# A change to a kernel

A Trainium2 kernel in raw Bass. Each change is traced through the code before it is run; then its result is given, and at the end why.

## The inputs

From the reference program:

~~~python
kernel_name = 'mk_conv_preact_d2_conv_nhwc384_r4_81de7d'
_drawn_inputs = setup_inputs
def setup_inputs(seed: int=0):
    np.random.seed(seed)
    _w = jnp.asarray
    def _rec_inputs():
        import jax
        import jax.numpy as jnp
        _gk = jax.random.key(seed)
        x = -0.0001476 + 0.9999 * jax.random.normal(jax.random.fold_in(_gk, 1), (32, 56, 56, 96), jnp.float32)
        return x
    x = _rec_inputs()
    def _L0_conv_setup():
        import jax, jax.numpy as jnp
        import numpy as np
        B, H, W, C = (32, 56, 56, 96)
        HEADS, K, PAD, STRIDE = (12, 3, 1, 2)
        KK = K * K
        key = jax.random.key(seed)
        ks = jax.random.split(key, 5)
        x = jax.random.normal(ks[0], (B, H, W, C), jnp.float32)
        W_v = jax.random.normal(ks[1], (C, C), jnp.float32) / np.float32(np.sqrt(C))
        W_a = jax.random.normal(ks[2], (C, KK * KK * HEADS), jnp.float32) / np.float32(np.sqrt(C))
        b_a = jnp.zeros((KK * KK * HEADS,), jnp.float32)
        W_o = jax.random.normal(ks[3], (C, C), jnp.float32) / np.float32(np.sqrt(C))
        b_o = jnp.zeros((C,), jnp.float32)
        return {'x': x, 'W_v': W_v, 'W_a': W_a, 'b_a': b_a, 'W_o': W_o, 'b_o': b_o}
    _L0_conv_all = _L0_conv_setup()
    _L0_conv_in = {k: v for k, v in _L0_conv_all.items() if k in ('W_v', 'W_a', 'b_a', 'W_o', 'b_o')}
    del _L0_conv_all
    def _L1_conv_setup():
        import jax, jax.numpy as jnp
        import numpy as np
        from jax import lax
        key = jax.random.key(seed)
        k1, k2 = jax.random.split(key)
        x = jax.random.normal(k1, (16, 28, 28, 96), dtype=jnp.float32)
        w = jax.random.normal(k2, (3, 3, 96, 1), dtype=jnp.float32)
        return {'x': x, 'w': w}
    _L1_conv_all = _L1_conv_setup()
    _L1_conv_in = {k: v for k, v in _L1_conv_all.items() if k in ('w',)}
    del _L1_conv_all
    return {'x': x, 'L0_conv_W_v': _L0_conv_in['W_v'], 'L0_conv_W_a': _L0_conv_in['W_a'], 'L0_conv_b_a': _L0_conv_in['b_a'], 'L0_conv_W_o': _L0_conv_in['W_o'], 'L0_conv_b_o': _L0_conv_in['b_o'], 'L1_conv_w': _L1_conv_in['w']}
def setup_inputs(seed=0):
    import zlib
    import numpy as np
    out = dict(_drawn_inputs(seed))
    spreads = {'L0_conv_b_a': (0.0, 0.58), 'L0_conv_b_o': (0.0, 0.1)}
    factors = {}
    for name, (base, spread) in spreads.items():
        noise = np.random.default_rng([zlib.crc32(name.encode()), seed]).standard_normal(out[name].shape)
        drawn = base * np.exp(spread * noise) if base else spread * noise
        out[name] = jnp.asarray(drawn.astype(out[name].dtype))
    for name, factor in factors.items():
        out[name] = (out[name] * factor).astype(out[name].dtype)
    return out
~~~

## The kernel

This version passes the check below. Parts that the changes do not touch are left out, as marked.

~~~python
import concourse.bass as bass
from concourse import mybir
from contextlib import ExitStack
BATCH, SIDE, CH = 32, 56, 96
HEADS, DIM, TAPS = 12, 8, 3
GROUP = 3
WIN = SIDE // 2
GRID = WIN + 1
PIX = SIDE * SIDE
PAD_P = SIDE + 2
PAD_V = SIDE + 3
TP, TT = 112, PIX // 112
HALF = WIN // 2
UNIT = HALF * WIN
ROWS = (HALF + 1, HALF)
PIX0 = (0, SIDE // 2 - 1)
PIXN = (SIDE // 2 + 2, SIDE // 2 + 1)
V_ROWS = 2 * (HALF - 1) + 5
KK = TAPS * TAPS
QN = KK * HEADS
PN = TAPS * HEADS
CHUNK = 448
SCALE = float(DIM) ** -0.5
AXIS = {
    0: [(0, [(0, 1, 0)]), (1, [(0, 1, 1)]), (2, [(0, 1, 2)])],
    1: [(0, [(0, 2, 0)]), (1, [(0, 2, 1)]), (2, [(0, 2, 2), (1, 0, 0)]), (3, [(1, 0, 1)]), (4, [(1, 0, 2)])],
}
CLASSES = [(1, 1), (1, 0), (0, 1), (0, 0)]
# ... lines 29 to 56 stand in the diff
        def sb(name, shape, dt=F32):
            return ctx.enter_context(nc.sbuf_tensor(name, shape, dt))
        def sem(name):
# ... lines 60 to 66 stand in the diff
        ba = sb("ba", [QN, KK])
        bo = sb("bo", [CH, 1])
        wc = sb("wc", [CH, KK])
        sg = sb("sg", [CH, KK])
        sg2 = sb("sg2", [CH, KK])
        half_neg = sb("half_neg", [CH, 1])
        eps = sb("eps", [CH, 1])
        tok_in = sb("tok_in", [TP, TT, CH])
        tok_out = sb("tok_out", [TP, TT, CH])
        X0 = sb("X0", [CH, PIX])
        XN = sb("XN", [CH, PIXN[0], SIDE])
        X1 = sb("X1", [CH, SIDE, SIDE])
        ACC = sb("ACC", [CH, SIDE, SIDE])
        XP = sb("XP", [CH, PAD_P, PAD_P])
        VAL = [sb(f"VAL{h}", [CH, V_ROWS, PAD_V]) for h in range(2)]
        pc = sb("pc", [CH, PIXN[0], WIN])
# ... lines 83 to 90 stand in the diff
        nmean = sb("nmean", [CH, 2])
        dev = sb("dev", [CH, 2])
        dev2 = sb("dev2", [CH, 2])
        gvar = sb("gvar", [CH, 2])
        gve = sb("gve", [CH, 2])
        rstd = sb("rstd", [CH, 2])
        shift = sb("shift", [CH, 2])
        bc = [ctx.enter_context(nc.psum_tensor(f"bc{b}", [128, 2, 512], F32)) for b in range(2)]
        acc = [ctx.enter_context(nc.psum_tensor(f"acc{b}", [128, 512], F32)) for b in range(2)]
        side = [ctx.enter_context(nc.psum_tensor(f"side{b}", [128, 512], F32)) for b in range(2)]
        weights_in = sem("weights_in")
        weights_up = sem("weights_up")
        pads_zero = sem("pads_zero")
        bcast_full = sem("bcast_full")
        prod_ready = sem("prod_ready")
        summed = sem("summed")
        y_added = sem("y_added")
        side_full = sem("side_full")
        side_read = sem("side_read")
        xn_ready = sem("xn_ready")
# ... lines 111 to 121 stand in the diff
        acc_init = sem("acc_init")
        x1_init = sem("x1_init")
        xp_ready = sem("xp_ready")
        tapped = sem("tapped")
# ... lines 126 to 143 stand in the diff
            if kind == V and which == 1:
                return s2
            if kind == OUT or (kind in (GA, GB) and which == 2):
                return cv
            return s1
        def until(eng, sm, value):
            if not isinstance(value, int) or value > 0:
                eng.wait_ge(sm, value)
        def skip(eng, sm, n=1):
            eng.drain().then_inc(sm, n)
# ... lines 154 to 157 left out
                body(i, True, True, True)
            body(BATCH - 1, False, True, True)
            body(BATCH, False, False, True)
        block = ctx.enter_context(nc.Block())
        @block.sync
        def _(sp):
            for dst, src in ((idn[:, :], ident), (grp[:, :], group), (wv[:, :], W_v), (wo[:, :], W_o),
# ... lines 165 to 171 stand in the diff
            sp.dma_start(wc[:, :], w_conv).then_inc(weights_in, 16)
# ... lines 173 to 180 stand in the diff
            def body(i, s1, s2, cv):
                if s1:
                    until(sp, side_full, use_done(i - 1, IN, 0, 6))
                    sp.dma_start(tok_in[:, :, :], x_v[i + 1]).then_inc(x_in, 16)
                if s2:
                    restack(i, 1)
                if s1:
                    restack(i, 0)
                if cv:
                    until(sp, side_read, use_done(i, OUT, 0, 6))
                    sp.dma_start(out_v[i - 1], tok_out[:, :, :]).then_inc(y_out, 16)
            steps(sp, body)
            sp.wait_ge(y_out, 16 * (BATCH + 1))
        @block.gpsimd
        def _(pool):
            nc.gpsimd.memset(half_neg[:, :], -0.5).then_inc(pads_zero, 1)
            nc.gpsimd.memset(eps[:, :], 1e-5).then_inc(pads_zero, 1)
            nc.gpsimd.memset(XP[:, :, :], 0.0).then_inc(pads_zero, 1)
# ... lines 199 to 205 stand in the diff
                n = 0 if h == 0 else 2
                until(pool, xn_ready, upto(2, i, h + 1))
                until(pool, pool_step, upto(4, i, n))
                r0 = 2 * (HALF if h else 0) - PIX0[h]
                nr = 2 * ROWS[h]
                xv = XN[:, r0:r0 + nr, :].rearrange("c r (w two) -> c r w two", two=2)
                nc.gpsimd.tensor_tensor(pc[:, 0:nr, :], xv[:, :, :, 0], xv[:, :, :, 1],
                                        ALU.add).then_inc(pool_step, 1)
                until(pool, pool_step, upto(4, i, n + 1))
                until(pool, side_full, use_done(i, LOG, 0, KK - 1) if h else use_done(i - 1, LOG, 1, KK - 1))
# ... lines 216 to 228 stand in the diff
                until(pool, side_read, use_done(i, GB, 2 if g else 1, 0))
                nc.gpsimd.tensor_tensor(gve[:, c], eps[:, :], gvar[:, c], ALU.subtract).then_inc(gn_scale, 1)
                until(pool, gn_scale, upto(6, i, n + 1))
                nc.gpsimd.tensor_tensor(rstd[:, c], gve[:, c], half_neg[:, :], ALU.pow).then_inc(gn_scale, 1)
# ... lines 233 to 254 stand in the diff
            act.wait_ge(weights_in, 16 * N_W)
            act.wait_ge(pads_zero, N_PADS)
            def read_use(i, n, kind, which, k):
                bank = side[n % 2]
                until(act, side_full, upto(N_USES, i, n + 1))
                if kind == V:
                    h = which
                    r0, r1 = V_CUTS[h][k], V_CUTS[h][k + 1]
                    if k == 0:
                        until(act, prod_ready, upto(BODY, i, 0 if h else SLOTS))
                    top_row = 1 - h
                    ins = nc.scalar.activation(
                        VAL[h][:, top_row + r0:top_row + r1, 1:1 + SIDE],
# ... lines 268 to 275 stand in the diff
                    if k == 0:
                        until(act, x1_init, upto(1, i, 1))
                    ins = nc.scalar.activation(X0t[:, 4 * k:4 * k + 4, :],
                                               bank[0:CH, 0:4 * TP].rearrange("c (t p) -> c t p", t=4), ACT.Identity)
                elif kind == OUT:
                    if k == 0:
                        act.wait_ge(y_out, 16 * i)
                    ins = nc.scalar.activation(tok_out[:, 4 * k:4 * k + 4, :],
                                               bank[0:TP, 0:4 * CH].rearrange("p (t c) -> p t c", t=4), ACT.Identity)
                else:
                    g = which - 1
# ... lines 287 to 309 stand in the diff
                until(act, pool_step, upto(4, i, 2 * h))
                until(act, side_read, use_done(i, V, 1 - h, 3))
                rows = slice(PIX0[h], PIX0[h] + PIXN[h])
                nc.scalar.activation(XN[:, 0:PIXN[h], :], X0i[:, rows, :], ACT.Identity,
                                     bias=shift[:, 0:1], scale=rstd[:, 0:1]).then_inc(xn_ready, 1)
            def start_acc(i):
                until(act, y_added, upto(8, i, 0))
                nc.scalar.activation(ACC[:, :, :], X1[:, :, :], ACT.Identity).then_inc(acc_init, 1)
            def start_x1(i):
                until(act, acc_init, upto(1, i, 1))
                until(act, side_read, use_done(i - 1, IN, 0, 6))
                nc.scalar.activation(X1[:, :, :], X0i, ACT.Identity, bias=bo[:, 0:1]).then_inc(x1_init, 1)
            def rimmed(i):
                until(act, gn_scale, upto(6, i, 3))
# ... lines 324 to 332 stand in the diff
                            if use_on(kind, which, s1, s2, cv):
# ... lines 334 to 353 stand in the diff
            dve.wait_ge(weights_in, 16 * N_W)
# ... lines 355 to 361 stand in the diff
            nc.vector.tensor_scalar(sg2[:, :], wc[:, :], 0.0, None, ALU.is_lt).then_inc(weights_up, 1)
            dve.wait_ge(weights_up, 5)
            nc.vector.tensor_tensor(sg[:, :], sg[:, :], sg2[:, :], ALU.subtract).then_inc(weights_up, 1)
            dve.wait_ge(weights_up, 6)
            nc.vector.tensor_tensor(sg[:, :], sg[:, :], wc[:, :], ALU.subtract).then_inc(weights_up, 1)
            dve.wait_ge(weights_up, 7)
            nc.vector.tensor_tensor(sg[:, :], sg[:, :], wc[:, :], ALU.add).then_inc(weights_up, 1)
            dve.wait_ge(weights_up, 8)
            dve.wait_ge(pads_zero, N_PADS)
            def product(i, g):
                h, s = divmod(g, SLOTS)
                if s == 0:
                    until(dve, side_read, use_done(i, V, 1, 3) if h else use_done(i - 1, V, 0, 3))
                (_, r0, c0, _), (_, r1, c1, _) = TERMS[2 * s:2 * s + 2]
                v0 = VAL[h][:, r0:r0 + 2 * HALF - 1:2, c0:c0 + 2 * WIN - 1:2]
                v = bass.AP(v0.tensor, v0.offset, [v0.ap[0], [(r1 - r0) * PAD_V + c1 - c0, 2], *v0.ap[1:]])
                until(dve, bcast_full, upto(BODY, i, g + 1))
                until(dve, summed, upto(BODY, i, g + 1 - PRODUCTS))
                b = bc[g % 2][0:CH, :, 0:UNIT].rearrange("c a (i j) -> c a i j", j=WIN)
                nc.vector.tensor_tensor(prod[:, g % PRODUCTS, :, :].rearrange("c a (i j) -> c a i j", j=WIN),
                                        b, v, ALU.mult).then_inc(prod_ready, 1)
            def add_class(i, h, c):
                until(dve, summed, upto(BODY, i, h * SLOTS + LAST[c] + 1))
                if h == 0 and c == 0:
                    until(dve, x1_init, upto(1, i, 1))
                pr, pq = CLASSES[c]
                r0 = 2 * HALF * h + pr
# ... lines 389 to 493 stand in the diff
            pe.wait_ge(weights_in, 16 * N_W)
            pe.wait_ge(weights_up, 2)
            pe.wait_ge(pads_zero, N_PADS)
            def fill_use(i, n, kind, which, k):
                bank = side[n % 2]
                until(pe, side_read, upto(N_USES, i, n - 1))
                if kind == V:
                    h = which
                    r0, r1 = V_CUTS[h][k], V_CUTS[h][k + 1]
                    if k == 0:
                        until(pe, xn_ready, upto(2, i, 0) if h else upto(2, i, 1))
                    last = nc.tensor.matmul(bank[0:CH, 0:(r1 - r0) * SIDE], wv[:, :], XN[:, r0:r1, :],
                                            start=True, stop=True)
                elif kind == LOG:
                    h = which
                    if k == 0:
                        until(pe, pool_step, upto(4, i, 2 * h + 2))
                    last = nc.tensor.matmul(bank[0:QN, 0:ROWS[h] * WIN], wa[:, k, :, :],
                                            pooled[:, 0:ROWS[h], :], start=True, stop=True)
                elif kind == IN:
                    if k == 0:
                        until(pe, x_in, 16 * (i + 2))
                    for t in range(4):
# ... lines 517 to 536 stand in the diff
                    for n, ((si, qi, ki), (sj, qj, kj)) in enumerate(who):
                        last = nc.tensor.matmul(
                            bc[g % 2][0:CH, a, 0:UNIT], sel[:, qj, :],
                            stack[h][:, qi, ki * TAPS + kj, si:si + HALF, sj:sj + WIN],
                            start=(n == 0), stop=(n == len(who) - 1))
# ... lines 542 to 556 stand in the diff
                    h, s = divmod(g, SLOTS)
                    if s2:
                        broadcast(i, g)
                        if g >= LAG:
                            add_up(i, g - LAG)
                    elif s1 and s == 0:
                        skip(pe, bcast_full, SLOTS)
                        skip(pe, summed, SLOTS)
                    if g < LAG and cv:
                        add_up(i - 1, BODY + g - LAG)
                    for n, (at, kind, which, k) in enumerate(USES):
                        if at == g:
                            if use_on(kind, which, s1, s2, cv):
                                fill_use(i, n, kind, which, k)
                            else:
                                skip(pe, side_full)
            steps(pe, body)
_INS = ["x", "L0_conv_W_v", "L0_conv_W_a", "L0_conv_b_a", "L0_conv_W_o", "L0_conv_b_o", "L1_conv_w"]
def kernel(**inputs):
    import numpy as np
    from concourse import bacc
    from concourse.bass_utils import run_bass_kernel_spmd
# ... lines 579 to 587 stand in the diff
        arrays["in_" + name] = np.ascontiguousarray(inputs[name])
    arrays["in_L1_conv_w"] = np.ascontiguousarray(np.asarray(inputs["L1_conv_w"]).reshape(KK, CH).T)
    arrays["ident"], arrays["group"], arrays["select"] = ident, group, select
    for name, a in arrays.items():
        args.append(nc.dram_tensor(name, a.shape, mybir.dt.from_np(a.dtype), kind="ExternalInput").ap())
    args.append(nc.dram_tensor("out", (BATCH, SIDE, SIDE, CH), mybir.dt.float32, kind="ExternalOutput").ap())
    build_program(nc, *args)
    r = run_bass_kernel_spmd(nc, [arrays], core_ids=[0])
    return r.results[0]["out"]
~~~

## The check

Each version is built for the chip and then run in the instruction-level simulator with its race detector on. The run must end, and the outputs must be finite and agree with the reference within bounds. A version can fail by a data race, a semaphore race, a deadlock, NaN or inf, wrong values, a read of memory that it has not written, or a refusal by the build. The simulator fills memory that was never written with NaN and refuses most reads of bytes that still belong to an earlier tile.

## Change 1, to the kernel above

~~~diff
--- before.py
+++ after.py
@@ -29,28 +29,46 @@
 TERMS = [(c, rv, cv, [(r, q) for r in rows for q in cols])
          for c, (pr, pc) in enumerate(CLASSES) for rv, rows in AXIS[pr] for cv, cols in AXIS[pc]]
 SLOTS = len(TERMS) // 2
+NOT_PRE = (0, 4, 14, 24, 30, 31)
 LAST = [max(n for n, t in enumerate(TERMS) if t[0] == c) // 2 for c in range(4)]
 BODY = 2 * SLOTS
-LAG = 2
+LAG = 3
 PRODUCTS = 4
 V_CUTS = ((0, 8, 16, 23, 30), (0, 8, 15, 22, 29))
+PARTS = 2
+PART_UP = 4096.0
+PRE = [s for s in range(SLOTS) if TERMS[2 * s][0] == TERMS[2 * s + 1][0] and s not in NOT_PRE]
 V, LOG, IN, OUT, GA, GB = "values", "logits", "in", "out", "mean", "var"
 USES = sorted(
-    [(0 + k, V, 1, k) for k in range(4)] + [(8, GA, 2, 0), (10, GB, 2, 0)]
-    + [(7 + k, IN, 0, k) for k in range(7)] + [(16, GA, 1, 0), (17, GB, 1, 0)]
-    + [(22 + k, LOG, 0, k) for k in range(KK)]
+    [(0 + k, V, 1, k) for k in range(4)] + [(9, GA, 2, 0), (11, GB, 2, 0)]
+    + [(7 + k, IN, 0, k) for k in range(7)] + [(17, GA, 1, 0), (18, GB, 1, 0)]
+    + [(23 + k, LOG, 0, k) for k in range(KK)]
     + [(SLOTS + k, V, 0, k) for k in range(4)]
-    + [(52 + k // 2, OUT, 0, k) for k in range(7)]
-    + [(SLOTS + 22 + k, LOG, 1, k) for k in range(KK)], key=lambda u: u[0])
+    + [(57 + k, OUT, 0, k) for k in range(7)]
+    + [(SLOTS + 23 + k, LOG, 1, k) for k in range(KK)], key=lambda u: u[0])
 N_USES = len(USES)
 assert N_USES % 2 == 0
+MAX, SUB, SUM, INV = "max", "subtract", "sum", "invert"
+SOFT = sorted([(base + at, what, h, n) for base, h in ((0, 1), (SLOTS, 0)) for what, ats in (
+    (MAX, (0, 1, 2, 3)), (SUB, (4, 5, 6)), (SUM, (8, 9, 10, 11)), (INV, (10, 11, 12, 13)))
+    for n, at in enumerate(ats)], key=lambda p: p[0])
+MUL, LOW = "multiply", "low"
+FINE = [(MUL, 0), (MUL, 1), (MUL, 2), (MUL, 3), (MUL, 4), (MUL, 5), (LOW, 0), (LOW, 1), (LOW, 2),
+        (MUL, 6), (MUL, 7), (MUL, 8), (LOW, 3), (LOW, 4), (LOW, 5), (LOW, 6), (LOW, 7), (LOW, 8)]
+FINE_AT = [14 + n * 13 // 18 for n in range(18)]
+def soft_no(what, h, n):
+    return next(m for m, p in enumerate(SOFT) if p[1:] == (what, h, n)) + 1
+def pre_no(g):
+    h, s = divmod(g, SLOTS)
+    return h * len(PRE) + PRE.index(s) + 1
 def use_no(kind, which, k):
     return next(n for n, u in enumerate(USES) if u[1:] == (kind, which, k))
-TAP_SLOTS = [11, 12, 18, 19, 24, 25, 27, 28, 35, 36, 40, 41, 43, 44, 46, 47, 49, 50]
+TAP_SLOTS = sorted(list(range(13, 32)) + [34, 38, 42, 45] + list(range(46, 57)) + [50, 54])
+assert len(TAP_SLOTS) == 36
 def upto(per_body, i, n):
     return (i + 1) * per_body + n
 def build_program(nc, x, W_v, W_a, b_a, W_o, b_o, w_conv, ident, group, select, out):
-    F32, BF16 = mybir.dt.float32, mybir.dt.bfloat16
+    F32, F16 = mybir.dt.float32, mybir.dt.float16
     ALU, ACT, AX = mybir.AluOpType, mybir.ActivationFunctionType, mybir.AxisListType
     ctx = ExitStack()
     with ctx:
@@ -60,7 +78,7 @@
             return ctx.enter_context(nc.semaphore(name))
         idn = sb("idn", [TP, TP])
         grp = sb("grp", [CH, CH])
-        sel = sb("sel", [3 * PN, TAPS, CH], BF16)
+        sel = sb("sel", [PARTS * PN, TAPS, CH], F16)
         wv = sb("wv", [CH, CH])
         wo = sb("wo", [CH, CH])
         wa = sb("wa", [CH, KK, KK, HEADS])
@@ -83,8 +101,8 @@
         pooled = sb("pooled", [CH, ROWS[0], WIN])
         att = sb("att", [QN, KK * ROWS[0] * WIN])
         top = sb("top", [QN, ROWS[0] * WIN])
-        parts = [sb(f"part{p}", [QN, KK, ROWS[0], GRID], BF16) for p in range(3)]
-        stack = [sb(f"stack{h}", [3 * PN, TAPS, KK, HALF + 1, GRID], BF16) for h in range(2)]
+        parts = [sb(f"part{p}", [QN, KK, ROWS[0], GRID], F16) for p in range(PARTS)]
+        stack = [sb(f"stack{h}", [PARTS * PN, TAPS, KK, HALF + 1, GRID], F16) for h in range(2)]
         prod = sb("prod", [CH, PRODUCTS, 2, UNIT])
         stats = sb("stats", [CH, 2, 7, 6])
         mv = sb("mv", [CH, 2, 2])
@@ -111,11 +129,13 @@
         pool_step = sem("pool_step")
         soft_step = sem("soft_step")
         exp_done = sem("exp_done")
+        inv_up = sem("inv_up")
+        scaled = sem("scaled")
         hi_done = sem("hi_done")
-        rest_done = sem("rest_done")
-        mid_done = sem("mid_done")
         lo_done = sem("lo_done")
+        pre_added = sem("pre_added")
         stacked = [sem(f"stacked{h}") for h in range(2)]
+        gn_chunk = sem("gn_chunk")
         gn_stat = sem("gn_stat")
         gn_dev = sem("gn_dev")
         gn_scale = sem("gn_scale")
@@ -126,18 +146,19 @@
         x_in = sem("x_in")
         y_out = sem("y_out")
         N_W = 8 + KK
-        N_PADS = 10
+        N_PADS = 9
         x_v = x.rearrange("b h w c -> b (h w) c").rearrange("b (p t) c -> b p t c", t=TT)
         out_v = out.rearrange("b h w c -> b (h w) c").rearrange("b (p t) c -> b p t c", t=TT)
-        soft_order = ["sub1", "sum1", "inv1", "mul1", "max0", "sub0", "sum0", "inv0", "mul0", "max1"]
         X0t = X0[:, :].rearrange("c (p t) -> c t p", t=TT)
         ACCf = ACC[:, :, :].rearrange("c h w -> c (h w)")
         ACCt = ACCf.rearrange("c (p t) -> c t p", t=TT)
         X0i = X0[:, :].rearrange("c (h w) -> c h w", w=SIDE)
         def a4(h):
             return att[:, 0:KK * ROWS[h] * WIN].rearrange("r (k i j) -> r k i j", k=KK, j=WIN)
-        def soft(i, name):
-            return upto(10, i, soft_order.index(name) + 1)
+        def soft_done(i, what, h, n):
+            return upto(len(SOFT), i, soft_no(what, h, n))
+        def turn(h):
+            return 0 if h else 1
         def use_done(i, kind, which, k):
             return upto(N_USES, i, use_no(kind, which, k) + 1)
         def use_on(kind, which, s1, s2, cv):
@@ -165,7 +186,7 @@
                              (bo[:, :], b_o.rearrange("(c o) -> c o", o=1)),
                              (tok_out[0:CH, 0:11, :].rearrange("c a b -> c (a b)")[:, 0:KK * QN], W_a)):
                 sp.dma_start(dst, src).then_inc(weights_in, 16)
-            sp.dma_start(tok_in[0:3 * PN, 0:TAPS, :], select).then_inc(weights_in, 16)
+            sp.dma_start(tok_in[0:PARTS * PN, 0:TAPS, :], select).then_inc(weights_in, 16)
             ba_v = b_a.rearrange("(n q k) -> q n k", n=HEADS, q=KK)
             for q in range(KK):
                 sp.dma_start(ba[q * HEADS:(q + 1) * HEADS, :], ba_v[q]).then_inc(weights_in, 16)
@@ -173,8 +194,8 @@
             sp.sem_inc(y_out, 16)
             sp.wait_ge(weights_up, 2)
             def restack(i, h):
-                for p, ready in enumerate((hi_done, mid_done, lo_done)):
-                    until(sp, ready, upto(2, i, 1 if h else 2))
+                for p, (ready, n) in enumerate(((hi_done, 3), (lo_done, KK))):
+                    until(sp, ready, upto(2 * n, i, n * (turn(h) + 1)))
                     for q in range(TAPS):
                         sp.dma_start(stack[h][p * PN:(p + 1) * PN, q, :, 0:ROWS[h], :],
                                      parts[p][q * PN:(q + 1) * PN, :, 0:ROWS[h], :]).then_inc(stacked[h], 16)
@@ -199,7 +220,7 @@
             for h in range(2):
                 nc.gpsimd.memset(VAL[h][:, :, :], 0.0).then_inc(pads_zero, 1)
                 nc.gpsimd.memset(stack[h][:, :, :, :, :], 0.0).then_inc(pads_zero, 1)
-            for p in range(3):
+            for p in range(PARTS):
                 nc.gpsimd.memset(parts[p][:, :, :, :], 0.0).then_inc(pads_zero, 1)
             pool.wait_ge(pads_zero, N_PADS)
             def pooling(i, h):
@@ -216,13 +237,23 @@
                 pv = pc[:, 0:nr, :].rearrange("c (r two) w -> c r two w", two=2)
                 nc.gpsimd.tensor_tensor(pooled[:, 0:ROWS[h], :], pv[:, :, 0, :], pv[:, :, 1, :],
                                         ALU.add).then_inc(pool_step, 1)
-            def split(i, h, first):
-                n = 1 if first else 2
-                av, hi, mid, lo = a4(h), *(p[:, :, 0:ROWS[h], 0:WIN] for p in parts)
-                until(pool, hi_done, upto(2, i, n))
-                nc.gpsimd.tensor_tensor(av, av, hi, ALU.subtract).then_inc(rest_done, 1)
-                until(pool, mid_done, upto(2, i, n))
-                nc.gpsimd.tensor_tensor(lo, av, mid, ALU.subtract).then_inc(lo_done, 1)
+            def fine(i, h, what, k):
+                n = ROWS[h] * WIN
+                m = KK * turn(h)
+                if what == MUL:
+                    until(pool, inv_up, upto(2, i, turn(h) + 1))
+                    a = att[:, k * n:(k + 1) * n]
+                    nc.gpsimd.tensor_tensor(a, a, top[:, 0:n], ALU.mult).then_inc(scaled, 1)
+                else:
+                    until(pool, hi_done, upto(6, i, 3 * turn(h) + k // 3 + 1))
+                    if k == 0:
+                        until(pool, stacked[1 - h], 96 * (i + 1))
+                    nc.gpsimd.tensor_tensor(parts[1][:, k, 0:ROWS[h], 0:WIN], a4(h)[:, k], parts[0][:, k, 0:ROWS[h], 0:WIN],
+                                            ALU.subtract).then_inc(lo_done, 1)
+            def pre_add(i, g):
+                until(pool, prod_ready, upto(BODY, i, g + 1))
+                p = prod[:, g % PRODUCTS, :, :]
+                nc.gpsimd.tensor_tensor(p[:, 0, :], p[:, 0, :], p[:, 1, :], ALU.add).then_inc(pre_added, 1)
             def norm_scale(i, g):
                 n = 0 if g else 3
                 c = slice(g, g + 1)
@@ -233,22 +264,29 @@
                 until(pool, gn_scale, upto(6, i, n + 2))
                 nc.gpsimd.tensor_tensor(shift[:, c], nmean[:, c], rstd[:, c], ALU.mult).then_inc(gn_scale, 1)
             def body(i, s1, s2, cv):
-                if cv:
-                    norm_scale(i, 1)
-                else:
-                    skip(pool, gn_scale, 3)
-                if s2:
-                    split(i, 1, True)
-                else:
-                    skip(pool, rest_done)
-                    skip(pool, lo_done)
-                if s1:
-                    norm_scale(i, 0)
-                    pooling(i, 0)
-                    split(i, 0, False)
-                    pooling(i, 1)
-                else:
-                    skip(pool, gn_scale, 3)
+                for g in range(BODY):
+                    h, s = divmod(g, SLOTS)
+                    on = s1 if h else s2
+                    for n, at in enumerate(FINE_AT):
+                        if at == s:
+                            if on:
+                                fine(i, 1 - h, *FINE[n])
+                            else:
+                                skip(pool, scaled if FINE[n][0] == MUL else lo_done)
+                    for at, do, sm, n, which in ((11, lambda: norm_scale(i, 1), gn_scale, 3, cv),
+                                                 (18, lambda: norm_scale(i, 0), gn_scale, 3, s1),
+                                                 (20, lambda: pooling(i, 0), pool_step, 2, s1),
+                                                 (51, lambda: pooling(i, 1), pool_step, 2, s1)):
+                        if at == g:
+                            if which:
+                                do()
+                            else:
+                                skip(pool, sm, n)
+                    if s in PRE:
+                        if s2:
+                            pre_add(i, g)
+                        elif s == PRE[0]:
+                            skip(pool, pre_added, len(PRE))
             steps(pool, body)
         @block.scalar
         def _(act):
@@ -268,8 +306,7 @@
                         bank[0:CH, 0:(r1 - r0) * SIDE].rearrange("c (r w) -> c r w", w=SIDE), ACT.Identity)
                 elif kind == LOG:
                     h, cols = which, ROWS[which] * WIN
-                    if k == 0:
-                        until(act, lo_done, upto(2, i, h + 1))
+                    until(act, lo_done, upto(2 * KK, i, KK * h + k + 1))
                     ins = nc.scalar.activation(att[:, k * cols:(k + 1) * cols], bank[0:QN, 0:cols],
                                                ACT.Identity, bias=ba[:, k:k + 1])
                 elif kind == IN:
@@ -287,23 +324,21 @@
                     ins = nc.scalar.activation((nmean if kind == GA else gvar)[:, g:g + 1], bank[0:CH, 0:1],
                                                ACT.Identity)
                 ins.then_inc(side_read, 1)
-            def expo(i, h, first):
-                n = 1 if first else 2
-                a = att[:, 0:KK * ROWS[h] * WIN]
-                until(act, soft_step, soft(i, f"sub{h}"))
+            def expo(i, h, n):
+                a = att[:, 3 * n * ROWS[h] * WIN:3 * (n + 1) * ROWS[h] * WIN]
+                until(act, soft_step, soft_done(i, SUB, h, n))
                 nc.scalar.activation(a, a, ACT.Exp, scale=SCALE).then_inc(exp_done, 1)
-            def top_part(i, h, first):
-                n = 1 if first else 2
-                until(act, soft_step, soft(i, f"mul{h}"))
-                if h:
-                    until(act, stacked[0], 144 * (i + 1))
-                else:
-                    until(act, stacked[1], 144 * (i + 1))
-                until(act, bcast_full, upto(BODY, i, 0 if h else SLOTS))
-                nc.scalar.activation(parts[0][:, :, 0:ROWS[h], 0:WIN], a4(h), ACT.Identity).then_inc(hi_done, 1)
-            def mid_part(i, h, first):
-                until(act, rest_done, upto(2, i, 1 if first else 2))
-                nc.scalar.activation(parts[1][:, :, 0:ROWS[h], 0:WIN], a4(h), ACT.Identity).then_inc(mid_done, 1)
+            def scale_up(i, h, n):
+                until(act, soft_step, soft_done(i, INV, h, 3))
+                t = top[:, 0:ROWS[h] * WIN]
+                nc.scalar.activation(t, t, ACT.Identity, scale=PART_UP).then_inc(inv_up, 1)
+            def first_part(i, h, n):
+                until(act, scaled, upto(2 * KK, i, KK * turn(h) + 3 * n + 3))
+                if n == 0:
+                    until(act, stacked[1 - h], 96 * (i + 1))
+                    until(act, bcast_full, upto(BODY, i, 0 if h else SLOTS))
+                nc.scalar.activation(parts[0][:, 3 * n:3 * n + 3, 0:ROWS[h], 0:WIN], a4(h)[:, 3 * n:3 * n + 3],
+                                     ACT.Identity).then_inc(hi_done, 1)
             def normed(i, h):
                 if h == 0:
                     until(act, gn_scale, upto(6, i, 6))
@@ -324,9 +359,13 @@
                 nc.scalar.activation(XP[:, 1:1 + SIDE, 1:1 + SIDE], ACC[:, :, :], ACT.Identity,
                                      bias=shift[:, 1:2], scale=rstd[:, 1:2]).then_inc(xp_ready, 1)
             def body(i, s1, s2, cv):
-                more = {2: ("acc", cv), 3: ("exp1", s2), 4: ("x1", s2), 9: ("hi1", s2), 12: ("xp", cv),
-                        15: ("mid1", s2), 19: ("xn0", s1), 34: ("exp0", s1), 41: ("hi0", s1),
-                        47: ("mid0", s1), 49: ("xn1", s1)}
+                more = [(3, start_acc, (i,), acc_init, cv), (4, start_x1, (i,), x1_init, s2),
+                        (12, rimmed, (i,), xp_ready, cv), (19, normed, (i, 0), xn_ready, s1),
+                        (50, normed, (i, 1), xn_ready, s1)]
+                for base, h, on in ((0, 1, s2), (SLOTS, 0, s1)):
+                    more += [(base + 4 + n, expo, (i, h, n), exp_done, on) for n in range(3)]
+                    more += [(base + 13, scale_up, (i, h, 0), inv_up, on)]
+                    more += [(base + at, first_part, (i, h, n), hi_done, on) for n, at in enumerate((16, 18, 22))]
                 for g in range(BODY):
                     for n, (at, kind, which, k) in enumerate(USES):
                         if at == g:
@@ -334,20 +373,12 @@
                                 read_use(i, n, kind, which, k)
                             else:
                                 skip(act, side_read)
-                    if g in more:
-                        name, on = more[g]
-                        do, sm = {
-                            "acc": (lambda: start_acc(i), acc_init), "x1": (lambda: start_x1(i), x1_init),
-                            "xp": (lambda: rimmed(i), xp_ready),
-                            "exp1": (lambda: expo(i, 1, True), exp_done), "exp0": (lambda: expo(i, 0, False), exp_done),
-                            "hi1": (lambda: top_part(i, 1, True), hi_done), "hi0": (lambda: top_part(i, 0, False), hi_done),
-                            "mid1": (lambda: mid_part(i, 1, True), mid_done), "mid0": (lambda: mid_part(i, 0, False), mid_done),
-                            "xn0": (lambda: normed(i, 0), xn_ready), "xn1": (lambda: normed(i, 1), xn_ready),
-                        }[name]
-                        if on:
-                            do()
-                        else:
-                            skip(act, sm)
+                    for at, do, what, sm, on in more:
+                        if at == g:
+                            if on:
+                                do(*what)
+                            else:
+                                skip(act, sm)
             steps(act, body)
         @block.vector
         def _(dve):
@@ -355,7 +386,7 @@
             wa_in = tok_out[0:CH, 0:11, :].rearrange("c a b -> c (a b)")[:, 0:KK * QN]
             nc.vector.tensor_scalar(wa[:, :, :, :], wa_in.rearrange("c (n q k) -> c k q n", n=HEADS, q=KK),
                                     0.25, None, ALU.mult).then_inc(weights_up, 1)
-            nc.vector.tensor_copy(sel[:, :, :], tok_in[0:3 * PN, 0:TAPS, :]).then_inc(weights_up, 1)
+            nc.vector.tensor_copy(sel[:, :, :], tok_in[0:PARTS * PN, 0:TAPS, :]).then_inc(weights_up, 1)
             nc.vector.tensor_scalar(wc[:, :], wc[:, :], -1.0, 1.0, ALU.max, ALU.min).then_inc(weights_up, 1)
             dve.wait_ge(weights_up, 3)
             nc.vector.tensor_scalar(sg[:, :], wc[:, :], 0.0, None, ALU.is_gt).then_inc(weights_up, 1)
@@ -389,105 +420,88 @@
                 xv = X1[:, r0:r0 + 2 * HALF - 1:2, pq:pq + 2 * WIN - 1:2]
                 nc.vector.tensor_tensor(xv, acc[c % 2][0:CH, 0:UNIT].rearrange("c (i j) -> c i j", j=WIN), xv,
                                         ALU.add).then_inc(y_added, 1)
-            def soft_max(i, h):
-                until(dve, side_read, use_done(i, LOG, h, KK - 1))
-                until(dve, soft_step, soft(i, f"max{h}") - 1)
-                n = ROWS[h] * WIN
-                nc.vector.tensor_reduce(top[:, 0:n], att[:, 0:KK * n].rearrange("r (k n) -> r n k", k=KK), AX.X,
-                                        ALU.max).then_inc(soft_step, 1)
-            def soft_sub(i, h):
-                n = ROWS[h] * WIN
-                until(dve, soft_step, soft(i, f"sub{h}") - 1)
-                a = att[:, 0:KK * n].rearrange("r (k n) -> r k n", k=KK)
-                nc.vector.tensor_tensor(a, a, top[:, 0:n].unsqueeze(1).broadcast_to([QN, KK, n]),
-                                        ALU.subtract).then_inc(soft_step, 1)
-            def soft_sum(i, h, first):
-                n = ROWS[h] * WIN
-                until(dve, exp_done, upto(2, i, 1 if first else 2))
-                nc.vector.tensor_reduce(top[:, 0:n], att[:, 0:KK * n].rearrange("r (k n) -> r n k", k=KK), AX.X,
-                                        ALU.add).then_inc(soft_step, 1)
-            def soft_div(i, h):
-                n = ROWS[h] * WIN
-                a = att[:, 0:KK * n].rearrange("r (k n) -> r k n", k=KK)
-                until(dve, soft_step, soft(i, f"sum{h}"))
-                nc.vector.reciprocal(top[:, 0:n], top[:, 0:n]).then_inc(soft_step, 1)
-                until(dve, soft_step, soft(i, f"inv{h}"))
-                nc.vector.tensor_tensor(a, a, top[:, 0:n].unsqueeze(1).broadcast_to([QN, KK, n]),
-                                        ALU.mult).then_inc(soft_step, 1)
-            def channel_stats(i, g):
-                n = 0 if g else 3
+            def soft(i, what, h, n):
+                w = ROWS[h] * WIN
+                c = slice(n * w // 4, (n + 1) * w // 4)
+                by_key = att[:, 0:KK * w].rearrange("r (k n) -> r k n", k=KK)
+                if what == MAX:
+                    if n == 0:
+                        until(dve, side_read, use_done(i, LOG, 0, KK - 1) if h == 0 else use_done(i - 1, LOG, 1, KK - 1))
+                        until(dve, scaled, upto(2 * KK, i, 0 if h else KK))
+                    ins = nc.vector.tensor_reduce(top[:, c], by_key.rearrange("r k n -> r n k")[:, c, :], AX.X, ALU.max)
+                elif what == SUB:
+                    if n == 0:
+                        until(dve, soft_step, soft_done(i, MAX, h, 3))
+                    a = by_key[:, 3 * n:3 * n + 3, :]
+                    ins = nc.vector.tensor_tensor(a, a, top[:, 0:w].unsqueeze(1).broadcast_to([QN, 3, w]), ALU.subtract)
+                elif what == SUM:
+                    if n == 0:
+                        until(dve, exp_done, upto(6, i, 3 * turn(h) + 3))
+                    ins = nc.vector.tensor_reduce(top[:, c], by_key.rearrange("r k n -> r n k")[:, c, :], AX.X, ALU.add)
+                else:
+                    until(dve, soft_step, soft_done(i, SUM, h, n))
+                    ins = nc.vector.reciprocal(top[:, c], top[:, c])
+                ins.then_inc(soft_step, 1)
+            def channel_stats(i, g, k):
                 if g:
                     until(dve, acc_init, upto(1, i, 1))
                 else:
                     until(dve, side_read, use_done(i, IN, 0, 6))
                 src = ACCf if g else X0[:, :]
-                for k in range(7):
-                    last = nc.vector.bn_stats(stats[:, g, k, :], src[:, CHUNK * k:CHUNK * (k + 1)])
-                last.then_inc(gn_stat, 1)
+                nc.vector.bn_stats(stats[:, g, k, :], src[:, CHUNK * k:CHUNK * (k + 1)]).then_inc(gn_chunk, 1)
             def channel_means(i, g):
                 nc.vector.bn_aggr(mv[:, g, :], stats[:, g, :, :].rearrange("c a b -> c (a b)")).then_inc(gn_stat, 1)
             def group_dev(i, g):
-                n = 0 if g else 3
+                n = 0 if g else 2
                 c = slice(g, g + 1)
                 until(dve, side_read, use_done(i, GA, 2 if g else 1, 0))
-                until(dve, gn_stat, upto(6, i, n + 2))
+                until(dve, gn_stat, upto(4, i, n + 1))
                 nc.vector.tensor_tensor(dev[:, c], mv[:, g, 0:1], nmean[:, c], ALU.add).then_inc(gn_dev, 1)
                 until(dve, gn_dev, upto(2, i, 1 if g else 2))
                 nc.vector.scalar_tensor_tensor(dev2[:, c], dev[:, c], dev[:, c], mv[:, g, 1:2], ALU.mult,
                                                ALU.add).then_inc(gn_stat, 1)
             def tap(i, n):
-                t, part = divmod(n, 2)
+                t, part = divmod(n, 4)
                 ty, tx = divmod(t, TAPS)
-                r0 = part * (SIDE // 2)
+                r0 = part * (SIDE // 4)
                 if n == 0:
                     until(dve, xp_ready, upto(1, i, 1))
-                until(dve, tapped, upto(18, i, n - 1))
-                a = ACC[:, r0:r0 + SIDE // 2, :]
-                nc.vector.scalar_tensor_tensor(a, XP[:, r0 + ty:r0 + ty + SIDE // 2, tx:tx + SIDE], sg[:, t:t + 1], a,
+                until(dve, tapped, upto(36, i, n - 3))
+                a = ACC[:, r0:r0 + SIDE // 4, :]
+                nc.vector.scalar_tensor_tensor(a, XP[:, r0 + ty:r0 + ty + SIDE // 4, tx:tx + SIDE], sg[:, t:t + 1], a,
                                                ALU.mult, ALU.add).then_inc(tapped, 1)
             add_at = {min(LAST[c] + LAG + 1, SLOTS - 1): c for c in range(3)}
             def body(i, s1, s2, cv):
-                plan = {0: ("sub1", s2), 2: ("stats1", cv), 3: ("mean1", cv), 5: ("sum1", s2), 7: ("div1", s2), 9: ("dev1", cv),
-                        15: ("stats0", s1), 16: ("mean0", s1), 17: ("dev0", s1), 31: ("max0", s1), 32: ("sub0", s1),
-                        36: ("sum0", s1), 38: ("div0", s1), 63: ("max1", s1)}
-                do = {"sub1": lambda: soft_sub(i, 1), "sum1": lambda: soft_sum(i, 1, True), "div1": lambda: soft_div(i, 1),
-                      "sub0": lambda: soft_sub(i, 0), "sum0": lambda: soft_sum(i, 0, False), "div0": lambda: soft_div(i, 0),
-                      "max0": lambda: soft_max(i, 0), "max1": lambda: soft_max(i, 1),
-                      "stats1": lambda: channel_stats(i, 1), "mean1": lambda: channel_means(i, 1), "mean0": lambda: channel_means(i, 0), "dev1": lambda: group_dev(i, 1),
-                      "stats0": lambda: channel_stats(i, 0), "dev0": lambda: group_dev(i, 0)}
+                plan = [(at, soft, (i, what, h, n), soft_step, s2 if h else s1) for at, what, h, n in SOFT]
+                plan += [(4 + k, channel_stats, (i, 1, k), gn_chunk, cv) for k in range(5)]
+                plan += [(7 + k, channel_stats, (i, 1, 5 + k), gn_chunk, cv) for k in range(2)]
+                plan += [(8, channel_means, (i, 1), gn_stat, cv), (10, group_dev, (i, 1), gn_stat, cv)]
+                plan += [(14 + k // 4, channel_stats, (i, 0, k), gn_chunk, s1) for k in range(7)]
+                plan += [(16, channel_means, (i, 0), gn_stat, s1), (18, group_dev, (i, 0), gn_stat, s1)]
+                plan += [(at, tap, (i, n), tapped, cv) for n, at in enumerate(TAP_SLOTS)]
                 for g in range(BODY):
                     h, s = divmod(g, SLOTS)
-                    if g == 3 and cv:
-                        until(dve, gn_stat, upto(6, i, 1))
+                    if g == 8 and cv:
+                        until(dve, gn_chunk, upto(14, i, 7))
                     if g == 16 and s1:
-                        until(dve, gn_stat, upto(6, i, 4))
+                        until(dve, gn_chunk, upto(14, i, 14))
                     if s2:
                         product(i, g)
-                    else:
-                        if s == 0 and s1:
-                            skip(dve, prod_ready, SLOTS)
-                            skip(dve, y_added, 4)
+                    elif s == 0 and s1:
+                        skip(dve, prod_ready, SLOTS)
+                        skip(dve, y_added, 4)
                     if s2 and s in add_at:
                         add_class(i, h, add_at[s])
                     if s == 2 and (s2 if h else cv):
                         add_class(i if h else i - 1, 1 - h, 3)
-                    if g in plan:
-                        name, on = plan[g]
-                        if on:
-                            do[name]()
-                        elif name.startswith("stats") or name.startswith("mean"):
-                            skip(dve, gn_stat)
-                        elif name.startswith("dev"):
-                            skip(dve, gn_stat)
-                            skip(dve, gn_dev)
-                        else:
-                            skip(dve, soft_step, 2 if name.startswith("div") else 1)
-                    for n, at in enumerate(TAP_SLOTS):
+                    for at, do, what, sm, on in plan:
                         if at == g:
-                            if cv:
-                                tap(i, n)
+                            if on:
+                                do(*what)
                             else:
-                                skip(dve, tapped)
+                                if do is group_dev:
+                                    skip(dve, gn_dev)
+                                skip(dve, sm)
             steps(dve, body)
         @block.tensor
         def _(pe):
@@ -517,20 +531,20 @@
                         last = nc.tensor.transpose(bank[0:CH, t * TP:(t + 1) * TP], tok_in[:, 4 * k + t, :], idn[:, :])
                 elif kind == OUT:
                     if k == 0:
-                        until(pe, tapped, upto(18, i, 18))
+                        until(pe, tapped, upto(36, i, 36))
                     for t in range(4):
                         last = nc.tensor.transpose(bank[0:TP, t * CH:(t + 1) * CH], ACCt[:, 4 * k + t, :],
                                                    idn[0:CH, 0:CH])
                 else:
                     g = which - 1
-                    until(pe, gn_stat, upto(6, i, (0 if g else 3) + (2 if kind == GA else 3)))
+                    until(pe, gn_stat, upto(4, i, (0 if g else 2) + (1 if kind == GA else 2)))
                     src = mv[:, g, 0:1] if kind == GA else dev2[:, g:g + 1]
                     last = nc.tensor.matmul(bank[0:CH, 0:1], grp[:, :], src, start=True, stop=True)
                 last.then_inc(side_full, 1)
             def broadcast(i, g):
                 h, s = divmod(g, SLOTS)
                 if s == 0:
-                    until(pe, stacked[h], 144 * (i + 1))
+                    until(pe, stacked[h], 96 * (i + 1))
                 until(pe, prod_ready, upto(BODY, i, g - 1))
                 for a in range(2):
                     _, _, _, who = TERMS[2 * s + a]
@@ -542,15 +556,18 @@
                 last.then_inc(bcast_full, 1)
             def add_up(i, g):
                 h, s = divmod(g, SLOTS)
-                until(pe, prod_ready, upto(BODY, i, g + 1))
-                for a in range(2):
+                if s in PRE:
+                    until(pe, pre_added, upto(2 * len(PRE), i, pre_no(g)))
+                else:
+                    until(pe, prod_ready, upto(BODY, i, g + 1))
+                for a in range(1 if s in PRE else 2):
                     t = 2 * s + a
                     c = TERMS[t][0]
                     first = t == 0 or TERMS[t - 1][0] != c
                     if first:
                         until(pe, y_added, upto(8, i, 4 * h + c - 1))
                     last = nc.tensor.matmul(acc[c % 2][0:CH, 0:UNIT], wo[:, :], prod[:, g % PRODUCTS, a, :],
-                                            start=first, stop=(t == len(TERMS) - 1 or TERMS[t + 1][0] != c))
+                                            start=first, stop=s == LAST[c] and (s in PRE or t == 2 * s + 1 or TERMS[t + 1][0] != c))
                 last.then_inc(summed, 1)
             def body(i, s1, s2, cv):
                 for g in range(BODY):
@@ -579,9 +596,9 @@
     ident = np.eye(TP, dtype=np.float32)
     chan = np.arange(CH)
     group = np.where(chan[:, None] // GROUP == chan[None, :] // GROUP, np.float32(-1.0 / GROUP), np.float32(0.0))
-    row = np.arange(3 * PN)
+    row = np.arange(PARTS * PN)
     select = ((row[:, None, None] // HEADS % TAPS == np.arange(TAPS)[None, :, None])
-              & (row[:, None, None] % HEADS == chan[None, None, :] // DIM)).astype(np.float32)
+              & (row[:, None, None] % HEADS == chan[None, None, :] // DIM)) * np.float32(1 / PART_UP)
     nc = bacc.Bacc("TRN2", target_bir_lowering=False, num_devices=1)
     arrays, args = {}, []
     for name in _INS:
~~~

### Trace

1. Hunks in order.
 - Constants: `NOT_PRE`, `PRE`, `LAG` 2 to 3, `PARTS = 2`, `USES` slots moved, new tables `SOFT`, `FINE`, `FINE_AT`, 36 `TAP_SLOTS`.
 - `sel`, `parts` and `stack` go from three BF16 parts to two F16 parts.
 - Semaphores `inv_up`, `scaled`, `pre_added` and `gn_chunk` are added; `rest_done` and `mid_done` go. `N_PADS` becomes 9.
 - Sync: `restack` issues 6 DMAs per half (96) and waits on `hi_done` and `lo_done`.
 - Pool: `fine` (multiply by `top`, low part), `pre_add` on `prod`, slot-driven body.
 - ACT: per-key `lo_done` wait before `att` is written, `expo` in thirds, `scale_up`, `first_part`.
 - DVE: `soft` in pieces, `channel_stats` per chunk, taps in quarters, new `plan`.
 - PE: `gn_stat` counts, the 96 counts, `add_up` with one matmul for `PRE` slots.
 - Host: `select` is scaled by 1/4096.

2. Slot table. Classes hold 25, 15, 15 and 9 terms, 64 in all, so `SLOTS` = 32, `BODY` = 64, `LAST` = 12, 19, 27, 31. Slots 12 and 27 are mixed. `PRE` therefore has 32 - 2 - 6 = 24 slots, 48 increments per body. The skip at `PRE[0]` = 1 gives 24 per half, which matches.

3. Does a `PRE` slot close its accumulation group? At s=19, t=38, `s == LAST[c] and (s in PRE ...)` is true, so it stops. At s=12, t=24 stops because term 25 is class 1, and t=25 starts class 1. At s=31 only t=63 stops. At s=20, t=40 is first. The groups are well formed.

4. `prod` reuse: `product(g)` waits `summed` g-3, so `add_up(g-4)` is done. That matmul waited on `pre_added` where Pool touches the slot. PE issues `add_up(g-4)` at step g-1, before broadcast g. Class adds fall at 16, 23 and 31, and at s=2 of the next half, where `add_up(31)` is at PE step 34. No cycle here.

5. Parts and stack. `restack` waits on 3 or 6 of `hi_done` and 9 or 18 of `lo_done` per body. For h=1 in body i, `first_part` waits `stacked[0]` at 96(i+1), which `restack(i-1, 0)` supplies. For h=0 it waits `stacked[1]` at 96(i+1), from `restack(i, 1)`. The old stack readers are covered by the `bcast_full` wait. Pads: 3 + 4 + 2 = 9, matching `N_PADS`. The F16 high part is at most 4096, and 2^-12 in `sel` is exact. The buffers shrink.

6. `FINE_AT` is 14,14,15,16,16,17,18,19,19,20,21,21,22,23,24,24,25,26. LOW 0 (slot 18) needs `first_part` 0 (ACT 16), which needs MUL 2 (slot 15). LOW 3 needs MUL 5 (17), and LOW 6 needs MUL 8 (21). All point backward. `top` is rewritten only after the `scaled` waits of `MAX`.

7. Is `att` safe when LOG h=0 overwrites the h=1 keys? ACT waits `lo_done` at k+1, but h=0 blocks are 420 columns and h=1 blocks 392. LOG k=4 writes 1680..2099, while LOW 5 reads 1960..2351. The wait of 5 covers only LOW 0 to 4. For k=2 and 3 the gap is closed indirectly: PE's `add_up(20+k)` waits on a `pre_add` placed after the needed LOW. For k=4, `add_up(24)` waits only on `prod_ready`, because 24 is in `NOT_PRE`, and LOW 5 sits in Pool slot 24. The last Pool event known to PE is `pre_add(23)`. No printed line orders LOW 5 before that write. In timing it has about three slots of slack, so it is an ordering gap that may never overlap. It first arises in body 0.

8. Softmax on DVE: `SOFT` order per half is MAX 0..3, SUB 0..2, SUM, then INV n after SUM n. `exp_done` reaches 3 from ACT slots 4 to 6, before SUM at 8. `soft_no` uses the same list. This closes.

9. Group statistics for g=0: chunks at `14 + k // 4` are slots 14 (four) and 15 (three). The wait `if g == 16 and s1: until(dve, gn_chunk, upto(14, i, 14))` comes after all seven. Good.

10. Group statistics for g=1. The plan is `(4 + k, channel_stats, (i, 1, k), ...) for k in range(5)`, slots 4, 5, 6, 7, 8, and `(7 + k, channel_stats, (i, 1, 5 + k), ...) for k in range(2)`, slots 7 and 8. So chunks 0, 1, 2, 3 and 5 are issued before slot 8, and chunks 4 and 6 in slot 8. Where is the wait? `if g == 8 and cv: until(dve, gn_chunk, upto(14, i, 7))` stands at the top of the g loop, ahead of `for at, do, what, sm, on in plan`. In stream order it precedes both slot-8 chunks.

11. Numbers for body 1, the first with `cv` (the output index `out_v[i - 1]` fits that). Body -1 gives 7 skips and 7 real chunks, 14. Body 0 gives 14 more, 28. The wait asks for 2·14 + 7 = 35. By the end of slot 7 the count is 28 + 5 = 33. Does another engine raise `gn_chunk`? Its printed increments are `channel_stats` and the skip in the same DVE plan; Pool, ACT, PE and Sync do not use it. DVE waits for two increments that only its own later instructions make. It stops for good, and `bcast_full` consumers, `prod_ready` waits and the rest stall behind it.

12. Remaining places. `gn_stat` is 4 per body: mean and deviation for each group, with PE waiting on 1, 2, 3, 4, consistent. Taps: `tapped` n-3 covers the same quarter's previous tap (n-4). OUT waits 36.

13. Weighing. The self-wait at slot 8 holds on every schedule and cannot be escaped: count 33 against 35. The `att` gap of step 7 comes in an earlier body but depends on whether the detector orders by semaphores or by actual overlap. The forecast is a hang in body 1, with the data race as the alternative.

Verdict before the run: it deadlocks (chance of passing: 3 in 100).

### Result

The version failed with a data race.

~~~text
RaceCondition: Single-core race (core 0)
WRITE(att) without proper synchronization with prior op READ(att) which is Pool instruction #79, but this WRITE is only synchronized with Pool instructions through #78.
Prior Instruction I-338 :  PL TensorTensor wait:S[hi_done]>=8 out=[dt.float16@part1_set+2175:[[3915, 108], [29, 14], [1, 28]]] in=[dt.float32@att_set+1960:[[3780, 108], [1, 392]], dt.float16@part0_set+2175:[[3915, 108], [29, 14], [1, 28]]] op=AluOpType.subtract  update:S[lo_done]++1
Current Instruction I-1193 : ACT Activation wait:S[lo_done]>=23 out=[dt.float32@att_set+1680:[[3780, 108], [1, 420]]] in=[dt.float32@side1_set:[[512, 108], [1, 420]], dt.float32@ba_set+4:[[9, 108], [1, 1]], 1, 0] func=ActivationFunctionType.Identity  update:S[side_read]++1
~~~

## Trying a fix

Step 7: `lo_done`>=23 is LOG k=4 in body 0, columns 1680 to 2099; Pool's read from 1960 is LOW 5, the 24th increment. Half 0 needs `min(k + 2, KK)`, half 1 k+1. Steps 10 and 11's self-wait also goes: wait and mean move to slot 9.

~~~diff
--- before.py
+++ after.py
@@ -307,5 +307,5 @@
                 elif kind == LOG:
                     h, cols = which, ROWS[which] * WIN
-                    until(act, lo_done, upto(2 * KK, i, KK * h + k + 1))
+                    until(act, lo_done, upto(2 * KK, i, KK * h + (k + 1 if h else min(k + 2, KK))))
                     ins = nc.scalar.activation(att[:, k * cols:(k + 1) * cols], bank[0:QN, 0:cols],
                                                ACT.Identity, bias=ba[:, k:k + 1])
@@ -476,5 +476,5 @@
                 plan += [(4 + k, channel_stats, (i, 1, k), gn_chunk, cv) for k in range(5)]
                 plan += [(7 + k, channel_stats, (i, 1, 5 + k), gn_chunk, cv) for k in range(2)]
-                plan += [(8, channel_means, (i, 1), gn_stat, cv), (10, group_dev, (i, 1), gn_stat, cv)]
+                plan += [(9, channel_means, (i, 1), gn_stat, cv), (10, group_dev, (i, 1), gn_stat, cv)]
                 plan += [(14 + k // 4, channel_stats, (i, 0, k), gn_chunk, s1) for k in range(7)]
                 plan += [(16, channel_means, (i, 0), gn_stat, s1), (18, group_dev, (i, 0), gn_stat, s1)]
@@ -482,5 +482,5 @@
                 for g in range(BODY):
                     h, s = divmod(g, SLOTS)
-                    if g == 8 and cv:
+                    if g == 9 and cv:
                         until(dve, gn_chunk, upto(14, i, 7))
                     if g == 16 and s1:
~~~

Every half-0 write now waits for all 392-column reads beneath its 420 columns; the last needed LOW is in Pool slot 26, before ACT slot 30, so no cycle arises. At slot 9 all seven `gn_chunk` increments precede the wait, and the mean still precedes `group_dev` at 10. PE issues broadcast 9 before its mean use, so DVE can reach it. The left-out lines and a further race hidden behind the first remain the risk. Chance of passing: 84 in 100.

The patched version passed the check.

The run confirms that the patched version passes; it was not run on a chip. The patch cures both faults and keeps the per-key waits and the chunked statistics. It gives up one key of overlap for eight of the nine half-0 writes, k=0 to 7, and moves the group-1 mean one slot later. No run tested the slot-9 hunk alone, or showed the hang it removes.

## Why change 1 failed

A write must be ordered, by its own wait or by a chain of waits, after every earlier read of its columns by another engine. A wait for k+1 keys does this by itself only where new block k does not run past the end of old block k, or where old block k is the last. The half-1 writes (392 columns over 420) keep within it; the half-0 writes (420 over 392) do not, and for k=4 no other chain of waits closed the gap. The race detector applies this by semaphores. The original kernel was protected by one `lo_done` wait at `k == 0`, for the whole split of the other half.

The second fault has its own rule: an engine that waits on a count which only it raises must have issued those increments first. Before the change `channel_stats` issued all seven chunks in one call, at slot 2, and raised `gn_stat` once, before the wait at slot 3.

The result on a chip could be wrong: the Trainium skill's architecture page, The Big Picture, says engines run unsynchronised and such access is a real hazard. A late LOW 5 would subtract from new logits. How often the two meet was not measured.

The trace in hindsight. Step 7 found the exact pair in body 0, and its arithmetic matches the message. It then softened this with "about three slots of slack, so it is an ordering gap that may never overlap". The slack was not backed by any wait.

Step 13 went wrong: it ranked the hang first and left open "whether the detector orders by semaphores or by actual overlap". The check names a race detector, and step 7 had already shown that no semaphore orders the pair. Body 0 also comes before body 1, so the race is met first.

The hang of steps 10 and 11 recounts correctly, but it was never seen in a run, as the race ended the first one. The patched version cannot meet it: its wait and mean stand in slot 9, after the chunks of slot 8.

To carry over. When one wait for a whole buffer becomes a wait per block, compare the column ranges of old and new blocks if their widths differ (392 and 420 here). An unordered pair found in an earlier body outranks a certain hang in a later one when a race detector is on.
